# A change to a kernel

A Trainium2 kernel in raw Bass. Each change is traced through the code before it is run; then its result is given, and at the end why.

## The inputs

From the reference program:

~~~python
kernel_name = 'mk_adaln_ffn_d2_seqx_r4_a8d78d'
~~~

The reference program's inputs, by name, type and shape:

~~~text
x: float32 [8, 512, 256]
itok_B_0_3: int32 [8]
itok_B_0_8: int32 [8]
L0_cond_lora_A: float32 [4, 16, 256]
L0_cond_lora_B: float32 [4, 256, 16]
L0_cond_lang_embed: float32 [4, 256]
L0_ffn_clip_x: float32 [1]
L0_ffn_clip_down: float32 [1]
L0_ffn_w_gate: float32 [704, 256]
L0_ffn_w_up: float32 [704, 256]
L0_ffn_w_down: float32 [256, 704]
L1_cond_W1: float32 [10, 256, 64]
L1_cond_b1: float32 [10, 64]
L1_cond_W2: float32 [10, 64, 256]
L1_cond_b2: float32 [10, 256]
L1_cond_gamma: float32 [10, 256]
L1_cond_beta: float32 [10, 256]
L1_ffn_Wr: float32 [256, 9]
L1_ffn_Wg: float32 [9, 256, 704]
L1_ffn_Wu: float32 [9, 256, 704]
L1_ffn_Wd: float32 [9, 704, 256]
~~~

## The kernel

This version passes the check below. Parts that the changes do not touch are left out, as marked.

~~~python
from contextlib import ExitStack
import concourse.bass as bass
from concourse import mybir
P = 128
T = 4096
H = 256
I = 704
NB = 8
# ... lines 9 to 19 stand in the diff
ALU = mybir.AluOpType
# ... lines 21 to 23 left out
I32 = mybir.dt.int32
F16 = mybir.dt.float16
AX = mybir.AxisListType.X
# ... lines 27 to 31 left out
SLOT = 6 * H
SOLO = 5
LOW = 2 * 32 + 2 + P
AHEAD = 6
def build_program(nc, xT, id0, id1, low, clips, wg, wu, wd, W1, b1, W2, b2, gam, bet,
                  LT, Wr, Wg, Wu, Wd, out):
    ctx = ExitStack()
    with ctx:
        Xs = nc.dram_tensor("rows", (ROWS, PAY), F32, kind="Internal").ap()
        big = ctx.enter_context(nc.sbuf_tensor("big", [P, E * EW], F32))
        small = ctx.enter_context(nc.sbuf_tensor("small", [P, 14000], F32))
        ps = ctx.enter_context(nc.psum_tensor("ps", [P, 8, 512], F32))
# ... lines 44 to 46 left out
        def carve(base, at, shape, dt=F32):
            n = 1
            for s in shape:
                n *= s
            words = n if dt not in (BF16, F16) else (n + 1) // 2
            v = base[:, at[0]:at[0] + words]
            at[0] += words
            if dt != F32:
                v = v.bitcast(dt)
            if dt in (BF16, F16):
                v = v[:, 0:n]
            if len(shape) == 2:
                v = v.rearrange("p (a b) -> p a b", a=shape[0])
            if len(shape) == 3:
                v = v.rearrange("p (a b c) -> p a b c", a=shape[0], b=shape[1])
            return v
# ... lines 63 to 70 left out
        base = carve(small, a, [E])
# ... lines 72 to 74 left out
        first_silu = carve(small, a, [2])
# ... lines 76 to 82 stand in the diff
        ids = carve(small, a, [16], I32)
        cl = carve(small, a, [2])
        sig = carve(small, a, [2])
        sc = carve(small, a, [16])
# ... lines 87 to 95 left out
        padT = carve(small, a, [PAY])
# ... lines 97 to 102 left out
        perm = carve(small, a, [E + 1])
        permI = carve(small, a, [E], I32)
        io9 = carve(small, a, [E])
        xsc = carve(small, a, [8])
# ... lines 107 to 114 stand in the diff
        xin = carve(big, [3456], [NB, 2, 512])
        al = [1400]
        LA = carve(big, al, [NB, LOW])
# ... lines 118 to 133 left out
        hq = carve(big, a7, [2, 6, 256], BF16)
# ... lines 135 to 137 left out
        hT1 = carve(small, a, [2, 256])
# ... lines 139 to 142 left out
        rstd = [carve(small, a, [2, 2]) for _ in range(2)]
        pay_at = a[0]
        pay = [carve(small, a, [4, PAY]) for _ in range(4)]
        Lg, Eq, L2, pos = [carve(small, a, [4, E]) for _ in range(4)]
        ohF = carve(small, a, [8 * E])
        df = carve(small, a, [4])
# ... lines 149 to 157 stand in the diff
        TG = carve(small, a, [NB, P + 2 * EC])
        bWr = carve(small, a, [NB * E])
        W2G = carve(small, a, [NB * EC])
# ... lines 161 to 167 stand in the diff
        assert al[0] <= 1400
        a = [common]
        ag = [common]
        hTE = [carve(small, ag, [11, P], F16) for _ in range(2)]
# ... lines 172 to 178 left out
        U = [carve(small, a, [TILES]) for _ in range(3)]
        assert a[0] <= pay_at
        xs = [carve(small, a, [PAY]) for _ in range(5)]
        xh = [carve(small, a, [2, H], F16) for _ in range(2)]
        xsT = [carve(small, a, [4, P], F16) for _ in range(2)]
        hid = [carve(small, a, [I]) for _ in range(2)]
# ... lines 185 to 191 stand in the diff
        raw8 = carve(small, a, [SLOT])
        assert a[0] <= 14000, a
        eb = [3 * EW + 6 * SLOT]
        hTEe = [carve(big, eb, [11, P], F16) for _ in range(3)]
        xse = [carve(big, eb, [PAY]) for _ in range(5)]
        xhe = [carve(big, eb, [2, H], F16) for _ in range(2)]
        xsTe = [carve(big, eb, [4, P], F16) for _ in range(2)]
        hide = [carve(big, eb, [I]) for _ in range(2)]
# ... lines 200 to 206 stand in the diff
            return lambda t: (first if t < SOLO else later)[t % len(later)]
        hB = bigf[:, 0:8 * 3072].rearrange("p (b c n) -> p b c n", b=8, c=6)
        cT = bigf[:, 8 * 3072:8 * 3072 + 8192].rearrange("p (b c) -> p b c", b=8)
        stage = bigf[:, 8 * EW:8 * EW + 4352]
        stg = stage[:, 0:1536].rearrange("p (c n) -> p c n", c=6)
        stu = stage[:, 1536:3072].rearrange("p (c n) -> p c n", c=6)
# ... lines 213 to 227 stand in the diff
                self.e, self.seen, self.n = e, {}, {}
            def wait_ge(self, name, value):
                if value > self.seen.get(name, 0):
                    self.seen[name] = value
                    self.e.wait_ge(S[name], value)
            def up(self, name):
                self.n[name] = self.n.get(name, 0) + 1
                return self.n[name]
        POOL_ONES, POOL_NEG, POOL_PAD, POOL_ID, POOL_IDH, POOL_TG = 3, 6, 20, 21, 22, 25
# ... lines 237 to 241 left out
        def use(s, ring):
            return s // ring + 1
# ... lines 244 to 246 left out
        def batch(of, b):
            if 0 <= b < NB:
                of(b)
        def hq_after(s):
            return 2 * (s + 1) if s < EARLY else EARLY + s + 1
# ... lines 252 to 267 left out
        load_at = {t: t - 5 for t in range(SOLO + 2, TILES)}
# ... lines 269 to 277 left out
        def halves_out(n):
# ... lines 279 to 281 left out
            hi, lo = bigf[:, o:o + w], bigf[:, o + w:o + 2 * w]
# ... lines 283 to 303 left out
        def bc9(v, inner):
            return v.rearrange("p (a n) -> p a n", a=1).to_broadcast([P, E, E]) if inner else v.rearrange(
                "p (n a) -> p n a", a=1).to_broadcast([P, E, E])
        def turned(j, k):
            return ps[:, (2 if j == 2 else 6) + k, :].bitcast(BF16)
        psx = ps[:, 4, :].bitcast(F16)
        def gated_chunk(c0, n):
            return ps[:, 5 if c0 < 5 else 6 if c0 < 8 else 4, :].bitcast(F16)[:, P * ((c0 - 5) % 3 if c0 >= 5 else c0):][:, 0:P * n]
# ... lines 312 to 318 stand in the diff
        a72 = step9.rearrange("p (a n) -> p a n", a=1).to_broadcast([P, TILES, E])
# ... lines 320 to 326 stand in the diff
        @block.sync
        def _(e):
# ... lines 329 to 361 left out
            def store_x1(s):
                w.wait_ge("x1", s + 1)
# ... lines 364 to 378 stand in the diff
                if n < AHEAD:
# ... lines 380 to 388 stand in the diff
                if j < 2:
                    e.dma_start(v, (Wg, Wu)[j][x_].rearrange("a p n -> p (a n)")).then_inc(s, 16)
                else:
                    v3 = v.rearrange("p (c n) -> p c n", c=6)
# ... lines 393 to 414 stand in the diff
                w.wait_ge("dn", t - 2)
                if t >= SOLO:
                    w.wait_ge("oneof", 1)
                e.dma_start_transpose(out=hTE_(t), in_=hh_(t)).then_inc(S[f"hT{t % 3}"], 16)
            e.dma_start(ids[0:1, 0:8], id0).then_inc(S["ids"], 16)
            e.dma_start(ids[0:1, 8:16], id1).then_inc(S["ids"], 16)
# ... lines 421 to 428 left out
            e.dma_start(std, wd.rearrange("(c p) i -> p c i", p=P)).then_inc(S["wd"], 16)
# ... lines 430 to 432 left out
                load_xk(s)
# ... lines 434 to 461 stand in the diff
                        load_piece(n + 3)
                for n in pieces(t - 2):
                    if 3 * E - 3 <= n < 3 * E - 1:
# ... lines 465 to 473 stand in the diff
                    load_piece(3 * E - 3)
            w.wait_ge("add1", 16 * (TILES // 2))
            w.wait_ge("add0", 16 * (TILES // 2))
# ... lines 477 to 484 stand in the diff
            off = {}
# ... lines 486 to 492 left out
            def keep_busy(n, bank):
                for _ in range(n):
                    e.matmul(ps[:, bank, :], onesb, onesb.rearrange("p (a n) -> p a n", a=1).to_broadcast([P, 4, P]), start=True, stop=True)
# ... lines 496 to 504 left out
            def expand(b):
# ... lines 506 to 511 left out
                m.then_inc(S["pc"], 1)
            def across(sc_value):
                w.wait_ge("sc", sc_value)
                w.wait_ge("const", POOL_PAD)
                w.wait_ge("wev", 2)
                e.matmul(ps[:, 7, 0:P], onesf, spread, start=True, stop=True).then_inc(S["par"], 1)
# ... lines 518 to 523 stand in the diff
                    o = 9 * t if t < 4 else 64
                    for u in range(min(t + 1, 4)):
# ... lines 526 to 531 stand in the diff
                w.wait_ge("rg", RG_ALL)
                w.wait_ge("const", POOL_TG)
# ... lines 534 to 717 left out
            for b in range(NB + 1):
# ... lines 719 to 726 left out
                if b < NB:
                    keep_busy(3, 0)
                step(adapter_in, 2 * b + 1)
                step(logits_and_rows, 2 * b + 1)
# ... lines 731 to 737 stand in the diff
# ... lines 738 to 742 left out
            for t in range(TILES + 3):
# ... lines 744 to 749 left out
                if 3 <= t <= TILES:
# ... lines 751 to 756 stand in the diff
# ... lines 757 to 765 left out
        def _(e):
# ... lines 767 to 831 left out
            def piece_sum(n):
                w.wait_ge(*in_after(n))
                if n == 0:
                    w.wait_ge("hq", hq_after(ST - 1))
                if n >= 9:
                    w.wait_ge("lo", n - 2 if n >= 3 * E - 3 else AHEAD)
                e.activation(halves_out(n)[0], slot_in(n), ACT.Square, accum_out=col(wsum, n)).then_inc(S["hsum"], 1)
# ... lines 839 to 844 stand in the diff
                w.wait_ge(f"xs{t % 5}", 16 * use(t, 5))
                w.wait_ge("xp", t - 1)
                e.activation(xh_(t)[:, 0, :], xs_(t)[:, 0:H], ACT.Copy).then_inc(S["xhi"], 1)
            def silu(t):
                w.wait_ge("gate", t + 1)
# ... lines 850 to 960 left out
        def _(e):
            w = Once(e)
            placed = {}
            def quantise_w(j):
                st, sem, n, qb = ((stg, "wg", 6, qg), (stu, "wu", 6, qg), (std, "wd", 2, qd))[j]
# ... lines 966 to 990 left out
                e.tensor_reduce(sc[:, at_:at_ + 1], parts, AX, ALU.max).then_inc(S["sc"], 1)
                w.wait_ge("sc", w.up("sc"))
                w.wait_ge("const", POOL_ID)
                e.tensor_scalar(spread, ident, sc[:, at_:at_ + 1], None, ALU.mult).then_inc(S["sc"], 1)
                w.up("sc")
                w.wait_ge("par", n + 1)
                e.tensor_reduce(sc[:, at_ + 1:at_ + 2], ps[:, 7, 0:P], AX, ALU.max).then_inc(S["sc"], 1)
                w.wait_ge("sc", w.up("sc"))
                w.wait_ge("sig", 1)
                e.tensor_scalar(sc[:, at_:at_ + 1], sc[:, at_ + 1:at_ + 2], sig[:, n:n + 1], 1.0 / 127.0, ALU.mult, ALU.mult).then_inc(S["sc"], 1)
# ... lines 1001 to 1075 left out
                    e.tensor_scalar(hq[:, s % 2], hB_of(s), MAGIC + 127.0, MAGIC, ALU.min, ALU.subtract).then_inc(S["hq"], 1)
                    w.wait_ge("hq", 2 * s + 1)
                    e.tensor_scalar(hq[:, s % 2], hq[:, s % 2], -128.0, None, ALU.max).then_inc(S["hq"], 1)
                else:
                    w.wait_ge("hu", s - EARLY + 1)
                    e.tensor_scalar(hq[:, s % 2], hq[:, s % 2], 255.0, -128.0, ALU.min, ALU.add).then_inc(S["hq"], 1)
# ... lines 1082 to 1093 left out
                e.tensor_tensor(base, ps[:, 6, 192:201], base, ALU.add).then_inc(S["pos"], 1)
            def gain(s):
                b, r = s // 2, s % 2
                pv = pay[b % 4][:, 2 * r:2 * r + 2, :]
                o = 2 + 2 * r
                w.wait_ge("ad", s + 1)
                w.wait_ge("lgt", b)
                w.wait_ge("sq", s - 1)
# ... lines 1102 to 1109 stand in the diff
            def logits(b):
# ... lines 1111 to 1120 left out
            def affine(s):
                b, r = s // 2, s % 2
                pv = pay[b % 4][:, 2 * r:2 * r + 2, :]
# ... lines 1124 to 1131 left out
                e.tensor_reduce(m1, Lg, AX, ALU.max).then_inc(S["rt"], 1)
                w.wait_ge("rt", w.up("rt"))
                e.tensor_tensor(Eq, Lg, bc(m1), ALU.is_equal).then_inc(S["rt"], 1)
                w.wait_ge("rt", w.up("rt"))
                e.tensor_tensor(Eq, Eq, D4, ALU.mult).then_inc(S["rt"], 1)
                w.wait_ge("rt", w.up("rt"))
                e.tensor_reduce(k1, Eq, AX, ALU.max).then_inc(S["rt"], 1)
                w.wait_ge("rt", w.up("rt"))
                e.tensor_tensor(oh1, D4, bc(k1), ALU.is_equal).then_inc(S["rt"], 1)
                w.wait_ge("rt", w.up("rt"))
                e.scalar_tensor_tensor(L2, oh1, -3.0e38, Lg, ALU.mult, ALU.add).then_inc(S["rt"], 1)
                placed["L2"] = w.up("rt")
                w.wait_ge("rt", placed["L2"])
                e.tensor_reduce(m2, L2, AX, ALU.max).then_inc(S["rt"], 1)
# ... lines 1146 to 1149 left out
                e.tensor_tensor(Eq, L2, bc(m2), ALU.is_equal).then_inc(S["rt"], 1)
                w.wait_ge("rt", w.up("rt"))
                e.tensor_tensor(Eq, Eq, D4, ALU.mult).then_inc(S["rt"], 1)
                w.wait_ge("rt", w.up("rt"))
                e.tensor_reduce(k2, Eq, AX, ALU.max).then_inc(S["rt"], 1)
                w.wait_ge("rt", w.up("rt"))
                e.tensor_tensor(oh2, D4, bc(k2), ALU.is_equal).then_inc(S["rt"], 1)
# ... lines 1157 to 1159 left out
            def payload(b):
                pv = pay[b % 4]
                w.wait_ge("ex", b + 1)
                e.tensor_scalar(ws, exd, 1.0, None, ALU.add).then_inc(S["rt"], 1)
                m_ws = w.up("rt")
                w.wait_ge("place", b + 1)
                e.tensor_tensor(poh.rearrange("p (k t n) -> p k t n", k=2, t=4), ohF.rearrange("p (k t n) -> p k t n", k=2, t=4),
                                pos.rearrange("p (a t) n -> p a t n", a=1).to_broadcast([P, 2, 4, E]), ALU.mult).then_inc(S["rt"], 1)
                m_poh = w.up("rt")
                w.wait_ge("rt", m_ws)
# ... lines 1170 to 1186 stand in the diff
                w.wait_ge("pm", w.up("pm"))
                e.scalar_tensor_tensor(key, key, 16.0, D4[:, 0, :], ALU.mult, ALU.add).then_inc(S["pm"], 1)
                w.wait_ge("pm", w.up("pm"))
                e.tensor_tensor(cmp9, bc9(key, True), bc9(key, False), ALU.is_gt).then_inc(S["pm"], 1)
                w.wait_ge("pm", w.up("pm"))
                e.tensor_reduce(key, cmp9, AX, ALU.add).then_inc(S["pm"], 1)
                w.wait_ge("pm", w.up("pm"))
                e.tensor_tensor(hot9, bc9(key, True), bc9(io9, False), ALU.is_equal).then_inc(S["pm"], 1)
                w.wait_ge("pm", w.up("pm"))
                e.tensor_tensor(cmp9, hot9, bc9(io9, True), ALU.mult).then_inc(S["pm"], 1)
                w.wait_ge("pm", w.up("pm"))
                e.tensor_reduce(perm[:, 0:E], cmp9, AX, ALU.add).then_inc(S["pm"], 1)
                w.wait_ge("pm", w.up("pm"))
                e.tensor_copy(permI, perm[:, 0:E]).then_inc(S["perm"], 1)
            def first_tiles():
                e.tensor_scalar(row5, perm[:, 0:1], float(REG), None, ALU.mult).then_inc(S["pm"], 1)
# ... lines 1203 to 1209 stand in the diff
                w.wait_ge("htopp", n + 1)
                e.tensor_scalar(un.bitcast(I32), top(n).bitcast(I32), 1, EXPO, ALU.logical_shift_right, ALU.bitwise_and).then_inc(S["hsc"], 1)
                w.wait_ge("hsc", w.up("hsc"))
                e.tensor_scalar(un, un, 2.0 ** -113, 2.0 ** 49, ALU.max, ALU.mult).then_inc(S["hsc"], 1)
                w.wait_ge("hsc", w.up("hsc"))
# ... lines 1215 to 1217 left out
                    e.tensor_scalar(col(wunx, n), un, xsc[:, 4:5], None, ALU.mult).then_inc(S["hsc"], 1)
                    w.up("hsc")
            def piece_lo(n, part):
                pw = PW[n % 3]
                hi, lo = halves_out(n)
# ... lines 1223 to 1234 left out
                e.scalar_tensor_tensor(U[j][:, t0:TILES], one_of[:, t0:TILES, k], src, U[j][:, t0:TILES], ALU.mult, ALU.add).then_inc(S["U"], 1)
            def table_counts():
                e.tensor_tensor(cnt, base, RB, ALU.subtract).then_inc(S["tb"], 1)
# ... lines 1238 to 1241 left out
                e.tensor_scalar(tmp, cnt, 1.0 / 128, 127.0 / 256, ALU.mult, ALU.add).then_inc(S["tb"], 1)
                w.wait_ge("tb", w.up("tb"))
                e.tensor_scalar(nt, tmp, MAGIC, MAGIC, ALU.add, ALU.subtract).then_inc(S["tb"], 1)
                m = w.up("tb")
                e.tensor_tensor(step9, perm[:, 1:E + 1], perm[:, 0:E], ALU.subtract).then_inc(S["tb"], 1)
                m_step = w.up("tb")
                w.wait_ge("tb", m)
                e.tensor_tensor(srt9, hot9, bc9(nt, True), ALU.mult).then_inc(S["tb"], 1)
                w.wait_ge("tb", w.up("tb"))
                e.tensor_reduce(nts, srt9, AX, ALU.add).then_inc(S["tb"], 1)
                m = w.up("tb")
                w.wait_ge("tb", m_step)
                e.tensor_scalar(step9, step9, float(REG), None, ALU.mult).then_inc(S["tb"], 1)
                m_step = w.up("tb")
                w.wait_ge("tb", m_step)
                e.scalar_tensor_tensor(step9, nts, -128.0, step9, ALU.mult, ALU.add).then_inc(S["tb"], 1)
                placed["step9"] = w.up("tb")
                e.tensor_tensor_scan(cum, one9, nts, 0.0, ALU.mult, ALU.add).then_inc(S["tb"], 1)
                placed["cum"] = w.up("tb")
            def table_rows():
                w.wait_ge("tb", placed["cum"])
                e.tensor_tensor(GE, i72, c72, ALU.is_ge).then_inc(S["tb"], 1)
                w.wait_ge("tb", w.up("tb"))
                w.wait_ge("tb", placed["step9"])
                e.tensor_tensor(GA, GE, a72, ALU.mult).then_inc(S["tb"], 1)
                w.wait_ge("tb", w.up("tb"))
                e.tensor_reduce(r72, GA, AX, ALU.add).then_inc(S["tb"], 1)
# ... lines 1269 to 1277 stand in the diff
                w.wait_ge("tb", w.up("tb"))
                e.tensor_scalar(d72[:, 0:1], e72[:, 0:1], float(E), None, ALU.is_equal)
                e.tensor_tensor(d72[:, 1:TILES], e72[:, 1:TILES], e72[:, 0:TILES - 1], ALU.subtract).then_inc(S["tb"], 1)
                w.wait_ge("tb", w.up("tb"))
                e.tensor_scalar(e72, e72, float(E - 1), float(2 * EW), ALU.min, ALU.mult).then_inc(S["tb"], 1)
                w.wait_ge("tb", w.up("tb"))
                e.tensor_copy(offI, e72).then_inc(S["offI"], 1)
                e.tensor_copy(turnI, d72).then_inc(S["turnI"], 1)
            def table_scales():
# ... lines 1287 to 1295 left out
                e.tensor_tensor(xh_(t)[:, 1, :], xs_(t)[:, 0:H], xh_(t)[:, 0, :], ALU.subtract).then_inc(S["xlo"], 1)
# ... lines 1297 to 1299 left out
                e.tensor_copy(xsT_(t), psx[:, 0:4 * P].rearrange("p (k n) -> p k n", k=4)).then_inc(S["xsT"], 1)
# ... lines 1301 to 1314 left out
                e.scalar_tensor_tensor(v, ps[:, 2:4, 0:352], factor(t, 1), v, ALU.mult, ALU.mult).then_inc(S["hid"], 1)
# ... lines 1316 to 1319 left out
                e.tensor_scalar(c[:, 1:2].bitcast(I32), c[:, 0:1].bitcast(I32), EXPO, None, ALU.bitwise_and).then_inc(S["hsc2"], 1)
                w.wait_ge("hsc2", 3 * t + 1)
                e.tensor_scalar(c[:, 1:2], c[:, 1:2], 2.0 ** -100, 2.0 ** -14, ALU.max, ALU.mult).then_inc(S["hsc2"], 1)
# ... lines 1323 to 1336 left out
                e.tensor_scalar(yw_(t), ps[:, down_bank(t), 0:H], wt_(t)[:, 3:4], factor(t, 2), ALU.mult, ALU.mult).then_inc(S["yw"], 1)
# ... lines 1338 to 1362 left out
            for n in range(6 * NB):
                b, c = divmod(n, 6)
                s = n % 4
# ... lines 1366 to 1373 stand in the diff
                if n >= 2 and (c == 4 if n + 1 > 6 * NB - 2 else c % 2):
# ... lines 1375 to 1383 left out
            for b in range(-1, NB):
# ... lines 1385 to 1396 left out
                batch(logits, b - 1)
                batch(first_choice, b - 1)
                step(clip_h, 2 * b + 2)
                batch(second_choice, b - 1)
                step(gain, 2 * b)
# ... lines 1402 to 1411 stand in the diff
            piece_scale(1)
# ... lines 1413 to 1417 left out
            affine(ST - 1)
            positions(last)
            payload(last)
# ... lines 1421 to 1431 stand in the diff
                if t == TILES:
# ... lines 1433 to 1451 left out
                    evac_gated(t - 2)
# ... lines 1453 to 1459 stand in the diff
        @block.gpsimd
        def _(e):
            w = Once(e)
            loose = dict(channel_multiplier=0, allow_small_or_imprecise_dtypes=True)
            def products(n):
# ... lines 1465 to 1500 stand in the diff
                if t >= SOLO:
                    w.wait_ge("turnI", 1)
                    w.wait_ge(f"add{t % 2}", 16 * use(t - 2, 2))
                    v = e.value_load(turnI[0:1, t:t + 1], min_val=0, max_val=E + 1)
                    with e.If_ne(e.to_reg(v), 0):
                        e.wait_ge(S[f"add{(t - 1) % 2}"], 16 * use(t - 1, 2))
# ... lines 1507 to 1519 stand in the diff
            e.memset(onesb, 1.0).then_inc(S["const"], 1)
            e.memset(onesf, 1.0).then_inc(S["const"], 1)
# ... lines 1522 to 1528 stand in the diff
            e.affine_select(out=tri, in_=tri, compare_op=ALU.is_ge, fill=1.0, base=0, pattern=[[-1, P]],
                            channel_multiplier=1).then_inc(S["const"], 1)
            e.iota(D4, [[0, 4], [-1, E]], base=E, **loose).then_inc(S["const"], 1)
            e.iota(RB, [[REG, E]], base=0, **loose).then_inc(S["const"], 1)
            e.iota(base, [[REG, E]], base=0, **loose).then_inc(S["const"], 1)
            e.iota(io9, [[1, E]], base=0, **loose).then_inc(S["const"], 1)
# ... lines 1535 to 1543 stand in the diff
            e.tensor_copy(TG[:, :, EC:EC + P], ident.rearrange("p (a n) -> p a n", a=1).to_broadcast([P, NB, P])).then_inc(S["const"], 1)
            e.memset(TG[:, :, E:EC], -1.0 / H).then_inc(S["const"], 1)
            e.memset(TG[:, :, EC + P + E:], -1.0 / H).then_inc(S["const"], 1)
            w.wait_ge("ids", 32)
            w.wait_ge("in0", 32)
            for b in range(NB):
                v = e.value_load(ids[0:1, 8 + b:9 + b], min_val=0, max_val=9)
                e.dma_start(LTs[:, b:b + 1, :], LT[bass.ds(v, 1)].rearrange("a p k -> p a k")).then_inc(S["lt"], 16)
            for n in range(0, 6 * NB, 2):
                products(n)
            power(0)
# ... lines 1555 to 1567 stand in the diff
# ... lines 1568 to 1624 left out
~~~

## The check

Each version is built for the chip and then run in the instruction-level simulator with its race detector on. The run must end, and the outputs must be finite and agree with the reference within bounds. A version can fail by a data race, a semaphore race, a deadlock, NaN or inf, wrong values, a read of memory that it has not written, or a refusal by the build. The simulator fills memory that was never written with NaN and refuses most reads of bytes that still belong to an earlier tile. The race detector takes semaphore waits and drains, with what follows from them, as order. Queue order serves between TensorE's matmuls and transposes, except in the row-tile case below; on another engine it does not order a compute instruction's write after an earlier compute instruction's read, whatever the distance. It also counts as data races, when nothing orders them, two engines on one PSUM bank and 32-partition quadrant, reads included; two matmuls from different row tiles of one tiling mode into one bank and quadrant; and two Pool instructions in which different Q7 cores both read or both write the same 16 partitions, the cores being counted from each operand's start partition. A wait on an engine's compute instruction covers its earlier compute instructions. Most reads of SBUF or PSUM bytes last written under another tensor's name are refused, padding included.

## Change 1, to the kernel above

~~~diff
--- before.py
+++ after.py
@@ -9,11 +9,12 @@
 E = 9
 REG = T + P
 TILES = T * 2 // P + E - 1
-DUMMY = E * REG
-SPARE = 8
-ROWS = DUMMY + SPARE * P
-PADS = 16 * (2 + SPARE)
-PAY = 260
+NONE = E * REG
+ROWS = T + P
+PADS = 16 * 3
+PAY = 259
+PAIRS = T * 2 // P
+PER_128 = 1.5 * 2.0 ** 30
 EC = E + 1
 EW = 4 * I + 6 * H
 MAGIC = 12582912.0
@@ -76,7 +77,7 @@
         first_exp = carve(small, a, [1])
         io72 = carve(small, a, [TILES])
         offI = carve(small, a, [TILES], I32)
-        rowI = carve(small, a, [TILES], I32)
+        IT = carve(small, a, [TILES], I32)
         turnI = carve(small, a, [TILES], I32)
         rowF = carve(small, a, [TILES])
         slotF = carve(small, a, [TILES])
@@ -107,8 +108,14 @@
         spread = carve(small, a, [P])
         identh = carve(small, a, [P], F16)
         row5 = carve(small, a, [1])
-        tok4 = carve(small, a, [4])
-        baseI = carve(small, a, [E], I32)
+        absent = carve(small, a, [1])
+        ioP = carve(small, a, [P])
+        value = carve(small, a, [PAIRS // 2])
+        q16 = carve(small, a, [PAIRS], F16)
+        r16 = carve(small, a, [TILES], F16)
+        pk = [carve(small, a, [8]) for _ in range(2)]
+        near, q128, slot8 = [carve(small, a, [8]) for _ in range(3)]
+        it5 = [carve(small, a, [SOLO]) for _ in range(4)]
         common = a[0] = a[0] + -a[0] % 8
         a = [common]
         a[0] += 2048
@@ -149,9 +156,7 @@
         exd = carve(small, a, [4])
         poh = carve(small, a, [8 * E])
         m1, k1, m2, k2, ws, rws = [carve(small, a, [4]) for _ in range(6)]
-        pk = carve(small, a, [8])
         OH = carve(small, a, [2, 36], BF16)
-        posI = [carve(small, a, [2, 4], I32) for _ in range(4)]
         cmp9, hot9 = [carve(small, a, [E, E]) for _ in range(2)]
         a[0] = max(a[0], stages_end)
         xk = carve(small, a, [2, 512])
@@ -161,7 +166,6 @@
         eps2 = carve(small, a, [2])
         gb = carve(small, a, [2, 32])
         assert a[0] <= 14000, a
-        padB = carve(big, [24000], [PAY])
         al = [0]
         GT, BW = [carve(big, al, [NB, 2, E]) for _ in range(2)]
         LTs = carve(big, al, [NB, 134])
@@ -185,7 +189,7 @@
         hh = [carve(small, a, [2 * I], F16) for _ in range(2)] + [carve(small, [wd_at], [2 * I], F16)]
         yw = [carve(small, a, [H]) for _ in range(3)]
         wt = [carve(small, a, [4]) for _ in range(9)]
-        tok = [carve(small, a, [1], I32) for _ in range(9)]
+        it72 = [carve(small, a, [TILES - SOLO]) for _ in range(4)]
         hc = [carve(small, a, [4]) for _ in range(4)]
         a[0] += -a[0] % 8
         hTE.append(carve(small, a, [11, P], F16))
@@ -200,7 +204,6 @@
         hhe = [carve(big, eb, [2 * I], F16) for _ in range(3)]
         yw_e = [carve(big, eb, [H]) for _ in range(3)]
         wte = [carve(big, eb, [4]) for _ in range(9)]
-        toke = [carve(big, eb, [1], I32) for _ in range(9)]
         hce = [carve(big, eb, [4]) for _ in range(4)]
         assert eb[0] <= 7 * EW + 1536
         def early(first, later):
@@ -213,15 +216,17 @@
         std = bigf[:, 32768:32768 + 1408].rearrange("p (c n) -> p c n", c=2)
         qg = stage[:, 3072:3072 + 768].bitcast(BF16).rearrange("p (c n) -> p c n", c=6)
         qd = stage[:, 0:704].bitcast(BF16).rearrange("p (c n) -> p c n", c=2)
+        lohot = carve(big, [8 * EW], [PAIRS, P], F16)
+        hot72 = carve(big, [2 * EW], [PAIRS, TILES], F16)
+        hot5 = carve(big, [2 * EW + PAIRS * TILES // 2], [48, SOLO], F16)
         stage_bf = stage[:, 0:768].bitcast(BF16)
-        names = ("const edge ids wg wu wr wd clip gb lt pad baseI par rgp xbp wt pt pc gu pd px hd ad rk htopp xp gate up dn "
+        names = ("const edge ids wg wu wr wd clip gb lt pad par rgp xbp wt pt pc gu pd px hd ad rk htopp xp gate up dn "
                  "gt tT cT wev sig xm sil ub w2g hy hu x1 relu sq bsc ex w2s hsum hhi xhi sg ha hhi2 "
                  "wq mx rg sc cs xb xq prod prodp hmx dg one hq x1T yl vpe g rstd aff lgt rt df oh place pos route "
-                 "pm perm first tb rowI slotF offI turnI oneof U hsc lo xlo xsT hid hsc2 hlo2 yw wc w "
-                 "pad0 pad1 add0 add1 xk0 xk1 xst0 xst1 xst2 par0 par1 par2 hT0 hT1 hT2 xs0 xs1 xs2 xs3 xs4 "
+                 "pm perm first tb slotF offI turnI oneof U hsc lo xlo xsT hid hsc2 hlo2 yw wc w "
+                 "pq lh hot slots ix it st0 st1 st2 st3 add0 add1 xk0 xk1 xst0 xst1 xst2 par0 par1 par2 hT0 hT1 hT2 xs0 xs1 xs2 xs3 xs4 "
                  "tgh tgl gvs gvv hl0 hl1 hl2 hl3").split()
         names += [f"in{b}" for b in range(NB)] + [f"hp{n}" for n in range(AHEAD)]
-        names += [f"sc{b}{t}" for b in range(4) for t in range(4)]
         S = {n: ctx.enter_context(nc.semaphore("s_" + n)) for n in names}
         class Once:
             def __init__(self, e):
@@ -312,7 +317,6 @@
         def down_bank(t):
             return {TILES - 2: 0, TILES - 1: 2}.get(t, 7)
         oh1, oh2 = [ohF[:, 36 * k:36 * k + 36].rearrange("p (t n) -> p t n", t=4) for k in range(2)]
-        posIf = [v.rearrange("p k t -> p (k t)") for v in posI]
         cnt, nt, cum, step9, one9, tmp, nts = tt9
         e72, r72, d72 = t72
         c72 = cum.rearrange("p (a n) -> p a n", a=1).to_broadcast([P, TILES, E])
@@ -320,7 +324,7 @@
         i72 = io72.rearrange("p (t a) -> p t a", a=1).to_broadcast([P, TILES, E])
         rest = slice(SOLO, TILES)
         xs_, xh_, xsT_, hid_, hh_, hTE_ = early(xse, xs), early(xhe, xh), early(xsTe, xsT), early(hide, hid), early(hhe, hh), early(hTEe, hTE)
-        yw_, wt_, tok_, hc_of = early(yw_e, yw), early(wte, wt), early(toke, tok), early(hce, hc)
+        yw_, wt_, hc_of = early(yw_e, yw), early(wte, wt), early(hce, hc)
         ST = 16
         last = NB - 1
         block = ctx.enter_context(nc.Block())
@@ -364,15 +368,10 @@
                 e.dma_start(out[256 * s:256 * s + 256, :].rearrange("(t p) n -> p t n", p=P),
                             x1[:, s % 3, :].rearrange("p (t n) -> p t n", t=2)).then_inc(S[f"xst{s % 3}"], 16)
             ranked = {}
-            def wait_scattered(b):
-                for t in range(4):
-                    w.wait_ge(f"sc{b % 4}{t}", 32 * use(b, 4))
-            def wait_rows():
-                w.wait_ge("pad", PADS)
-                w.wait_ge("pad0", 80)
-                w.wait_ge("pad1", 64)
-                for b in range(last - 3, last + 1):
-                    wait_scattered(b)
+            def store_rows(b):
+                w.wait_ge("route", b + 1)
+                w.wait_ge("aff", 2 * b + 2)
+                e.dma_start(Xs[512 * b:512 * b + 512, :].rearrange("(t p) n -> p t n", p=P), pay[b % 4]).then_inc(S[f"st{b % 4}"], 16)
             def load_piece(n):
                 k, j = divmod(n, 3)
                 w.wait_ge("perm", 1)
@@ -380,9 +379,11 @@
                     w.wait_ge("hq", hq_after(ST - 1))
                 elif k < E - 1:
                     w.wait_ge("lo", n - 2 if n >= AHEAD + 3 else 0)
+                    w.wait_ge("slots", 2)
                 else:
                     w.wait_ge("lo", n if j else 0)
-                    wait_rows()
+                    for b in range(last - 3, last + 1):
+                        w.wait_ge(f"st{b % 4}", 16 * use(b, 4))
                 if k not in ranked:
                     ranked[k] = e.value_load(permI[0:1, k:k + 1], min_val=0, max_val=E - 1)
                 x_, v, s = bass.ds(ranked[k], 1), slot_in(n), S[in_after(n)[0]]
@@ -393,22 +394,6 @@
                     e.dma_start(v3[:, 0:5, :], Wd[x_, 0:640].rearrange("a (c p) n -> p (a c) n", p=P)).then_inc(s, 16)
                     e.dma_start(v3[0:64, 5, :], Wd[x_, 640:704].rearrange("a p n -> p (a n)")).then_inc(s, 16)
                     e.dma_start(v3[64:128, 5, :], Wd[x_, 640:704].rearrange("a p n -> p (a n)")).then_inc(s, 16)
-            def load_rows(t):
-                if t < SOLO:
-                    w.wait_ge("first", 1)
-                    w.wait_ge("hq", hq_after(ST - 1))
-                    w.wait_ge("pd", ST)
-                    lb = 4 if t == 0 else 5
-                    for b in range(lb - 3, lb + 1):
-                        wait_scattered(b)
-                else:
-                    w.wait_ge("rowI", 1)
-                    wait_rows()
-                    if t >= SOLO + 5:
-                        w.wait_ge("xlo", t - 4)
-                        w.wait_ge("wc", 4 * (t - 4))
-                v = e.value_load(rowI[0:1, t:t + 1], min_val=0, max_val=ROWS - P)
-                e.dma_start(xs_(t), Xs[bass.ds(v, P), :]).then_inc(S[f"xs{t % 5}"], 16)
             def turn_hid(t):
                 w.wait_ge("hhi2", t + 1)
                 w.wait_ge("hlo2", t + 1)
@@ -434,28 +419,24 @@
             w.wait_ge("const", POOL_PAD)
             for k in range(2):
                 e.dma_start(out[T + P * k:T + P * k + P, :], padT[:, 0:H]).then_inc(S["pad"], 16)
-            for k in range(SPARE):
-                r = DUMMY + P * k
-                e.dma_start(Xs[r:r + P, :], (padT, padB)[k % 2]).then_inc(S["pad"], 16)
+            e.dma_start(Xs[T:T + P, :], padT).then_inc(S["pad"], 16)
             for i in range(2, ST):
                 load_xk(i)
                 if i >= 6 and i % 2 == 0:
                     load_l1(i // 2)
                 store_x1(i - 2)
+                if i % 2 == 0 and i >= 6:
+                    store_rows((i - 6) // 2)
+            store_rows(5)
             load_piece(0)
             load_piece(1)
             store_x1(ST - 2)
             store_x1(ST - 1)
             load_piece(2)
-            load_rows(0)
+            store_rows(6)
             load_piece(3)
-            for t in range(1, SOLO):
-                load_rows(t)
             load_piece(4)
-            w.wait_ge("baseI", 1)
-            for x in range(E):
-                v = e.value_load(baseI[0:1, x:x + 1], min_val=0, max_val=DUMMY - P)
-                e.dma_start(Xs[bass.ds(v, P), :], padT).then_inc(S[f"pad{x % 2}"], 16)
+            store_rows(last)
             for t in range(TILES + 3):
                 for n in pieces(t - 3):
                     if AHEAD <= n and n + 3 < 3 * E - 3:
@@ -465,9 +446,6 @@
                         load_piece(n + 1)
                 if 0 <= t - 1 < TILES - BY_PE:
                     turn_hid(t - 1)
-                for u in range(SOLO, TILES):
-                    if load_at[u] == t:
-                        load_rows(u)
                 if 2 <= t <= SOLO:
                     load_piece(t + 3)
                 if t == SOLO:
@@ -477,8 +455,6 @@
             for s in range(ST - 3, ST):
                 w.wait_ge(f"xst{s % 3}", 16 * use(s, 3))
             w.wait_ge("pad", PADS)
-            w.wait_ge("pad0", 80)
-            w.wait_ge("pad1", 64)
         @block.tensor
         def _(e):
             w = Once(e)
@@ -518,6 +494,8 @@
             def rank(b):
                 oh = OH[:, b % 2, :]
                 w.wait_ge("pos", b)
+                if b == last:
+                    w.wait_ge("it", 1)
                 w.wait_ge("xb", XB_UN)
                 w.wait_ge("oh", b + 1)
                 for t in range(5):
@@ -526,6 +504,21 @@
                         m = e.matmul(ps[:, 6, 128 + o:128 + o + 9], tri if u == t else onesb, oh[:, 9 * u:9 * u + 9],
                                      start=(u == 0), stop=(u == min(t, 3)))
                 m.then_inc(S["rk"], 1)
+            def slots_first():
+                w.wait_ge("hot", 1)
+                w.wait_ge("lh", 6)
+                w.wait_ge("pos", NB - 1)
+                for i in range(48):
+                    m = e.matmul(ps[:, 6, 256:256 + SOLO], lohot[:, i, :], hot5[:, i, :], start=(i == 0), stop=(i == 47))
+                m.then_inc(S["slots"], 1)
+            def slots_rest():
+                w.wait_ge("lh", NB)
+                w.wait_ge("pos", NB)
+                for k in range(2):
+                    w.wait_ge("hot", k + 2)
+                    for i in range(32 * k, 32 * k + 32):
+                        m = e.matmul(ps[:, 6, 256:256 + TILES - SOLO], lohot[:, i, :], hot72[:, i, SOLO:TILES], start=(i == 0), stop=(i == PAIRS - 1))
+                m.then_inc(S["slots"], 1)
             def logits_and_rows(s):
                 b = s // 2
                 w.wait_ge("sq", s - 1)
@@ -731,7 +724,7 @@
                 step(adapter_out, 2 * b)
             keep_busy(12, 0)
             piece_top(0)
-            keep_busy(6, 0)
+            slots_first()
             piece_top(1)
             keep_busy(10, 0)
             rank(last)
@@ -751,6 +744,8 @@
                     down(t - 3)
                 if 0 < t < TILES:
                     proj(t, 1)
+                if t == 1:
+                    slots_rest()
                 if t == TILES - 1:
                     turn_gated_hi(TILES - 2)
                     turn_gated_lo(TILES - 2)
@@ -839,6 +834,8 @@
                 w.wait_ge("hsum", 2 * n + 1)
                 e.activation(col(wsb, n), col(wsum, n), ACT.Copy).then_inc(S["hsum"], 1)
             def piece_hi(n):
+                if n >= 6:
+                    w.wait_ge("slots", 2)
                 w.wait_ge("hsc", sc_after(n))
                 e.activation(halves_out(n)[0], slot_in(n), ACT.Copy, scale=col(wsc, n)).then_inc(S["hhi"], 1)
             def x_hi(t):
@@ -1102,8 +1099,7 @@
                 e.tensor_copy(yl[:, r, :, :], ps[:, o:o + 2, P:P + EC]).then_inc(S["yl"], 1)
                 w.wait_ge("yl", s + 1)
                 w.wait_ge(f"par{b % 3}", 96 * use(b, 3))
-                for t in range(4):
-                    w.wait_ge(f"sc{b % 4}{t}", 32 * (b // 4))
+                w.wait_ge(f"st{b % 4}", 16 * (b // 4))
                 for t in range(2):
                     m = e.scalar_tensor_tensor(halves(pv[:, t, 0:H]), psC(s, t), yl[:, r, t, E:EC], halves(gS[:, b % 3, :]), ALU.add, ALU.mult)
                 m.then_inc(S["g"], 1)
@@ -1170,17 +1166,41 @@
                 e.reciprocal(rws, ws).then_inc(S["rt"], 1)
                 m_rws = w.up("rt")
                 w.wait_ge("rt", m_poh)
-                e.tensor_reduce(pk, poh.rearrange("p (a n) -> p a n", n=E), AX, ALU.add).then_inc(S["rt"], 1)
+                w.wait_ge("pq", 4 * b - 4)
+                e.tensor_reduce(pk[b % 2], poh.rearrange("p (a n) -> p a n", n=E), AX, ALU.add).then_inc(S["rt"], 1)
                 m_pk = w.up("rt")
                 w.wait_ge("rt", m_rws)
-                for t in range(4):
-                    w.wait_ge(f"sc{b % 4}{t}", 32 * (b // 4))
+                w.wait_ge(f"st{b % 4}", 16 * (b // 4))
                 e.tensor_tensor(pv[:, :, 257], exd, rws, ALU.mult)
-                e.tensor_scalar(pv[:, :, 259].bitcast(I32), tok4, float(4 * P * b), None, ALU.add)
+                e.tensor_copy(pv[:, :, 256], rws)
                 w.wait_ge("rt", m_pk)
-                e.tensor_copy(posIf[b % 4], pk)
-                e.tensor_copy(pv[:, :, 256], rws)
-                e.tensor_copy(pv[:, :, 258], pk[:, 0:4]).then_inc(S["route"], 1)
+                e.tensor_copy(pv[:, :, 258], pk[b % 2][:, 0:4]).then_inc(S["route"], 1)
+            def same_tile(out_, q_, r_, m, n):
+                e.tensor_tensor(out_, q_.rearrange("p (i a) -> p i a", a=1).to_broadcast([P, m, n]),
+                                r_.rearrange("p (a t) -> p a t", a=1).to_broadcast([P, m, n]), ALU.is_equal).then_inc(S["hot"], 1)
+            def hot_first():
+                w.wait_ge("first", 1)
+                w.wait_ge("lh", 6)
+                same_tile(hot5, q16[:, 0:48], r16[:, 0:SOLO], 48, SOLO)
+            def hot_rest():
+                w.wait_ge("slotF", 1)
+                w.wait_ge("lh", NB)
+                for k in range(2):
+                    same_tile(hot72[:, 32 * k:32 * k + 32, :], q16[:, 32 * k:32 * k + 32], r16, 32, TILES)
+            def rest_rows():
+                token_rows(2, SOLO, TILES - SOLO, it72)
+            def token_rows(k, at_, n, tmp):
+                v, low_, none_, both = tmp
+                w.wait_ge("slots", k)
+                w.wait_ge("const", POOL_PAD)
+                e.tensor_copy(v, ps[:, 6, 256:256 + n]).then_inc(S["ix"], 1)
+                w.wait_ge("ix", w.up("ix"))
+                e.scalar_tensor_tensor(low_, v, 0.0, v, ALU.is_gt, ALU.subtract)
+                e.tensor_scalar(none_, v, 0.0, absent, ALU.is_equal, ALU.mult).then_inc(S["ix"], 1)
+                w.wait_ge("ix", w.up("ix"))
+                e.tensor_tensor(both, none_, low_, ALU.subtract).then_inc(S["ix"], 1)
+                w.wait_ge("ix", w.up("ix"))
+                e.tensor_scalar(IT[:, at_:at_ + n], both, float(T // 2), None, ALU.add).then_inc(S["it"], 1)
             def order_experts():
                 w.wait_ge("pos", 6)
                 e.tensor_tensor(key, base, RB, ALU.subtract).then_inc(S["pm"], 1)
@@ -1203,7 +1223,7 @@
                 w.wait_ge("pm", w.up("pm"))
                 e.tensor_scalar(rowF[:, 0:SOLO], io72[:, 0:SOLO], 128.0, row5, ALU.mult, ALU.add).then_inc(S["pm"], 1)
                 w.wait_ge("pm", w.up("pm"))
-                e.tensor_copy(rowI[:, 0:SOLO], rowF[:, 0:SOLO])
+                e.tensor_scalar(r16[:, 0:SOLO], rowF[:, 0:SOLO], 1.0 / 128, None, ALU.mult)
                 e.tensor_scalar(slotF[:, 0:SOLO], rowF[:, 0:SOLO], pcol, None, ALU.add).then_inc(S["first"], 1)
             def piece_scale(n):
                 un = col(wun, n)
@@ -1269,9 +1289,9 @@
                 w.wait_ge("tb", w.up("tb"))
                 e.scalar_tensor_tensor(r72, io72, 128.0, r72, ALU.mult, ALU.add).then_inc(S["tb"], 1)
                 w.wait_ge("tb", w.up("tb"))
-                e.tensor_scalar(rowF[:, rest], r72[:, rest], row5, float(ROWS - P), ALU.add, ALU.min).then_inc(S["tb"], 1)
+                e.tensor_scalar(rowF[:, rest], r72[:, rest], row5, float(NONE), ALU.add, ALU.min).then_inc(S["tb"], 1)
                 w.wait_ge("tb", w.up("tb"))
-                e.tensor_copy(rowI[:, rest], rowF[:, rest]).then_inc(S["rowI"], 1)
+                e.tensor_scalar(r16[:, rest], rowF[:, rest], 1.0 / 128, None, ALU.mult)
                 e.tensor_scalar(slotF[:, rest], rowF[:, rest], pcol, None, ALU.add).then_inc(S["slotF"], 1)
             def table_experts():
                 e.tensor_reduce(e72, GE, AX, ALU.add).then_inc(S["tb"], 1)
@@ -1366,8 +1386,6 @@
                 if n % 2:
                     w.wait_ge("sil", n + 1)
                     w.wait_ge("gu", n + 1)
-                    if b == last:
-                        w.wait_ge("pad", PADS)
                     e.scalar_tensor_tensor(hB[:, b, c, :], ps[:, 4 + s, :], cs[:, 1, c:c + 1], sgb[:, s, :], ALU.mult, ALU.mult).then_inc(S["prod"], 1)
                 if c == 0 and b + 1 < NB:
                     clip_x(b + 1)
@@ -1402,10 +1420,12 @@
             affine(ST - 3)
             gain(ST - 1)
             positions(last - 1)
+            hot_first()
             variance(last)
             payload(last - 1)
             affine(2 * last - 2)
             piece_scale(0)
+            token_rows(1, 0, SOLO, it5)
             logits(last)
             first_choice(last)
             second_choice(last)
@@ -1421,11 +1441,10 @@
             affine(ST - 2)
             piece_scale(2)
             w.wait_ge("pos", NB)
-            e.tensor_copy(baseI, base).then_inc(S["baseI"], 1)
             piece_lo(2, (0, 1))
             w.wait_ge("route", NB)
             w.wait_ge("ad", ST)
-            chunks = (table_counts, table_rows, table_experts, table_scales)
+            chunks = ((table_counts, table_rows, hot_rest), (rest_rows, table_experts), (table_scales,))
             for t in range(TILES + 3):
                 if 0 <= t - 1 < TILES:
                     times(t - 1)
@@ -1453,7 +1472,8 @@
                 for n in pieces(t - 1):
                     piece_scale(n)
                 if t < len(chunks):
-                    chunks[t]()
+                    for part in chunks[t]:
+                        part()
                 for n in range(3, 3 * E):
                     if max(begin[n] + 1, len(chunks) - 1) == t:
                         unscale(n)
@@ -1465,36 +1485,56 @@
                 b, c = divmod(n, 6)
                 w.wait_ge("ub", n // 2 + 1)
                 w.wait_ge("sil", n + 1)
-                if b == last:
-                    w.wait_ge("pad", PADS)
                 e.tensor_tensor(hB[:, b, c, :], ub[:, (n // 2) % 2, :], sgb[:, n % 4, :], ALU.mult).then_inc(S["prodp"], 1)
             def power(b):
                 w.wait_ge("vpe", b + 1)
                 w.wait_ge("aff", 2 * b - 2)
                 w.wait_ge("lgt", b - 1)
                 e.tensor_tensor(rstd[b % 2], vpe, mhalf, ALU.pow).then_inc(S["rstd"], 1)
-            def scatter(b, half):
+            def slot_hot(b):
                 w.wait_ge("route", b + 1)
-                w.wait_ge("aff", 2 * b + 2 - half)
-                for t in range(2 * half, 2 * half + 2):
-                    for k in range(2):
-                        e.indirect_dma_start(out=Xs[:, :], out_offset=bass.IndirectOffsetOnAxis(ap=posI[b % 4][:, k, t:t + 1], axis=0),
-                                             in_=pay[b % 4][:, t, :], in_offset=None).then_inc(S[f"sc{b % 4}{t}"], 16)
+                w.wait_ge("const", POOL_PAD)
+                w.wait_ge("lh", b)
+                e.tensor_scalar(near, pk[b % 2], -63.5, PER_128, ALU.add, ALU.add).then_inc(S["pq"], 1)
+                w.wait_ge("pq", 4 * b + 1)
+                e.tensor_scalar(q128, near, PER_128, None, ALU.subtract).then_inc(S["pq"], 1)
+                w.wait_ge("pq", 4 * b + 2)
+                e.tensor_scalar(q16[:, 8 * b:8 * b + 8], q128, 1.0 / 128, None, ALU.mult).then_inc(S["pq"], 1)
+                e.tensor_tensor(slot8, pk[b % 2], q128, ALU.subtract).then_inc(S["pq"], 1)
+                w.wait_ge("pq", 4 * b + 4)
+                for i in range(8):
+                    m = e.tensor_scalar(lohot[:, 8 * b + i, :], ioP, slot8[:, i:i + 1], value[:, 4 * b + i % 4:4 * b + i % 4 + 1], ALU.is_equal, ALU.mult)
+                m.then_inc(S["lh"], 1)
+            def gather(t):
+                if t < SOLO:
+                    w.wait_ge("first", 1)
+                    w.wait_ge("it", 1)
+                    w.wait_ge("hq", hq_after(ST - 1))
+                    w.wait_ge("pd", ST)
+                    for b in range(2, 6):
+                        w.wait_ge(f"st{b % 4}", 16 * use(b, 4))
+                else:
+                    w.wait_ge("it", 2)
+                    for b in range(4, NB):
+                        w.wait_ge(f"st{b % 4}", 16 * use(b, 4))
+                    if t >= SOLO + 5:
+                        w.wait_ge("xlo", t - 4)
+                        w.wait_ge("wc", 3 * (t - 4))
+                w.wait_ge("pad", PADS)
+                e.indirect_dma_start(out=xs_(t), out_offset=None, in_=Xs[:, :],
+                                     in_offset=bass.IndirectOffsetOnAxis(ap=IT[:, t:t + 1], axis=0)).then_inc(S[f"xs{t % 5}"], 16)
             def side(t):
                 x_, w_ = xs_(t), wt_(t)
                 w.wait_ge(f"xs{t % 5}", 16 * use(t, 5))
-                if t >= 9:
-                    w.wait_ge(f"add{(t - 9) % 2}", 16 * use(t - 9, 2))
-                e.tensor_copy(tok_(t), x_[:, 259:260].bitcast(I32)).then_inc(S["wc"], 1)
                 w.wait_ge("yw", t - 8)
                 w.wait_ge("first" if t < SOLO else "slotF", 1)
                 e.tensor_scalar(w_[:, 0:1], x_[:, 258:259], slotF[:, t:t + 1], 1.0, ALU.is_equal, ALU.subtract).then_inc(S["wc"], 1)
-                w.wait_ge("wc", 4 * t + 2)
+                w.wait_ge("wc", 3 * t + 1)
                 e.tensor_scalar(w_[:, 1:2], w_[:, 0:1], x_[:, 257:258], None, ALU.mult).then_inc(S["wc"], 1)
                 e.tensor_scalar(w_[:, 2:3], w_[:, 0:1], 1.0, x_[:, 256:257], ALU.add, ALU.mult).then_inc(S["wc"], 1)
             def weigh(t):
                 w_ = wt_(t)
-                w.wait_ge("wc", 4 * t + 4)
+                w.wait_ge("wc", 3 * t + 3)
                 w.wait_ge("hsc2", 3 * t + 3)
                 e.tensor_scalar(w_[:, 3:4], w_[:, 2:3], w_[:, 1:2], hc_of(t)[:, 1:2], ALU.subtract, ALU.mult).then_inc(S["w"], 1)
             def add_rows(t):
@@ -1507,13 +1547,10 @@
                 w.wait_ge("yw", t + 1)
                 for s in range(ST - 3, ST):
                     w.wait_ge(f"xst{s % 3}", 16 * use(s, 3))
-                if t >= SOLO:
-                    w.wait_ge("pad", PADS)
-                    w.wait_ge("pad0", 80)
-                    w.wait_ge("pad1", 64)
-                elif t >= 2:
+                w.wait_ge("pad", PADS)
+                if 2 <= t < SOLO:
                     w.wait_ge(f"add{t % 2}", 16 * use(t - 2, 2))
-                e.indirect_dma_start(out=out[:, :], out_offset=bass.IndirectOffsetOnAxis(ap=tok_(t), axis=0),
+                e.indirect_dma_start(out=out[:, :], out_offset=bass.IndirectOffsetOnAxis(ap=IT[:, t:t + 1], axis=0),
                                      in_=yw_(t), in_offset=None, compute_op=ALU.add).then_inc(S[f"add{t % 2}"], 16)
             e.memset(ident, 0.0).then_inc(S["const"], 1)
             e.memset(tri, 0.0).then_inc(S["const"], 1)
@@ -1522,7 +1559,7 @@
             e.memset(mhalf, -0.5).then_inc(S["const"], 1)
             e.memset(negm, 128.0 - MAGIC).then_inc(S["const"], 1)
             e.memset(padT, 0.0).then_inc(S["const"], 1)
-            e.memset(padB, 0.0).then_inc(S["const"], 1)
+            e.iota(ioP, [[1, P]], base=0, **loose).then_inc(S["const"], 1)
             w.wait_ge("const", 8)
             e.affine_select(out=ident, in_=ident, compare_op=ALU.not_equal, fill=1.0, base=0, pattern=[[-1, P]],
                             channel_multiplier=1).then_inc(S["const"], 1)
@@ -1535,9 +1572,10 @@
             e.memset(perm[:, E:E + 1], float(E)).then_inc(S["const"], 1)
             e.iota(io72, [[1, TILES]], base=0, **loose).then_inc(S["const"], 1)
             e.iota(pcol, [[0, 1]], base=0, channel_multiplier=1, allow_small_or_imprecise_dtypes=True).then_inc(S["const"], 1)
-            for k, v in enumerate((padT, padB)):
-                e.iota(v[:, 259:260].bitcast(I32), [[0, 1]], base=T + P * k, channel_multiplier=1).then_inc(S["const"], 1)
-            e.iota(tok4, [[P, 4]], base=0, channel_multiplier=1, allow_small_or_imprecise_dtypes=True).then_inc(S["const"], 1)
+            for k in range(2):
+                e.iota(value[:, 16 * k:16 * k + 16], [[P, 16]], base=k - (1 - k) * T // 2, channel_multiplier=1,
+                       allow_small_or_imprecise_dtypes=True).then_inc(S["const"], 1)
+            e.iota(absent, [[0, 1]], base=T // 2, channel_multiplier=1, allow_small_or_imprecise_dtypes=True).then_inc(S["const"], 1)
             w.wait_ge("const", POOL_PAD)
             e.tensor_copy(identb, ident).then_inc(S["const"], 1)
             e.tensor_copy(identh, ident).then_inc(S["const"], 1)
@@ -1555,13 +1593,19 @@
             for b in range(1, NB + 2):
                 batch(power, b)
                 if b >= 2:
-                    scatter(b - 2, 0)
-                    scatter(b - 2, 1)
+                    slot_hot(b - 2)
+                if b == NB:
+                    for t in range(SOLO):
+                        gather(t)
             side(0)
             side(1)
             for t in range(TILES + 3):
                 if 2 <= t < TILES + 2:
                     weigh(t - 2)
+                if t == 1:
+                    gather(SOLO)
+                if 1 <= t < TILES - 5:
+                    gather(t + 5)
                 if t >= 3:
                     add_rows(t - 3)
                 if t + 2 < TILES:
~~~

### Trace

1. The hunks in order.
   - Constants: `DUMMY`, `SPARE` go; `NONE = E * REG`; `ROWS = T + P`; `PAY` 259; `PADS` 48.
   - Carves: `rowI` becomes `IT`; `tok4`, `baseI`, `posI`, `tok`, `padB` go. New: `absent`, `ioP`, `value`, `q16`, `r16`, two `pk`, `near/q128/slot8`, `it5`, `it72`. `lohot`, `hot72`, `hot5` lie in `big`.
   - Semaphores: `sc*`, `pad0/1`, `baseI`, `rowI` go; `pq lh hot slots ix it st0-3` come.
   - Sync: `store_rows` stores by token; `load_rows` and the region pads go; `load_piece` waits on `slots` and `st`.
   - Tensor: `slots_first`, `slots_rest` in bank 6, columns 256 on; `rank(last)` waits on `it`.
   - Scalar: `piece_hi` waits on `slots`. Vector: `payload`, `same_tile`, `token_rows`, `r16`, chunks.
   - Pool: `slot_hot`, `gather`, three `wc` per tile, `add_rows` indexed by `IT`, new iotas.

2. Do the `const` counts still match? Memsets and `ioP` give 8, the two `affine_select` 10, D4, RB, base, io9 14, perm, io72, pcol 17, two `value` iotas 19, `absent` 20. `POOL_PAD` is 20. Pads: two `out` stores and one `Xs` store, 3 * 16 = 48 = `PADS`.

3. Is the slot split exact? `PER_128` is 1.5 * 2^30, where fp32 spacing is 128. For pk = 128m + r, r - 63.5 lies within ±63.5, so `near` rounds to 128m. `q16` is at most 296 and fp16 holds it. `slot8` is 0..127. `value` is token - 2048 for tokens below 2048 (-2048..-1) and token - 2047 above (1..2048), nonzero and exact in fp16.

4. Does `token_rows` invert that? `low_` = (v > 0) - v, `both` = none - low, plus 2048. v = -2048 gives 0; v = 1 gives 2048; v = 2048 gives 4095; v = 0 gives 2048 + p + 2048 = T + p. All lie below `ROWS` = 4224. The wait values of `ix` run 1, 2, 3, then 4, 5, 6, and follow the writes.

5. Can the first five tiles be decided from six batches? The top expert by then holds at least ceil(6144/9) = 683 pairs, above 640. `hot_first` waits on `lh` 6 and `first`; `r16[:, 0:SOLO]` is written just before the `first` increment. `gather(0..4)` waits for `st` of batches 2..5, whose counts 16, 16, 32, 32 include batches 0 and 1. `store_rows(6)` writes rows 3072 on, while those gathers name tokens below 3072.

6. Are `st` waits ambiguous? Store 6 follows `route` 7, and `payload(6)` waits `st2` for 16 first. Store b + 4 cannot start before store b has been waited for.

7. Bank 6: `slots_first` waits on `pos` 7, after the vector engine's earlier reads there; `rank(last)` waits on `it` 1, after the vector copy of columns 256..260. `slots_rest` waits on `pos` 8. `piece_top` and some bank-6 users are left out. The printed waits order the new accesses.

8. Buffers in `big`: `hot72` spans 2*EW for 2304 words, the third expert's slot. `load_piece` with 2 <= k < E - 1 and `piece_hi` with n >= 6 wait on `slots` 2. `piece_sum` needs the load first. `hot5` follows `hot72` inside an old `hB` block, already clipped.

9. Deadlock? `slots_first` needs `lh` 6, from `slot_hot(5)` at Pool b = 7, before the gathers at b = 8. `gather(0)` needs `it` 1, which follows `slots` 1. `slot_hot(7)` comes after five gathers. `slots_rest` needs `hot` 3 from trip 0 of the vector loop, and `rest_rows` in trip 1 then waits on it. Nothing printed closes a cycle.

10. `pk` ring: `payload(b)` waits `pq` 4b - 4, so `slot_hot(b - 2)` has read its copy. Pool temporaries are reused after `lh` b. `xs` reuse at t = 10 waits `xlo` 6 and `wc` 18, three per tile for six tiles. `side` writes three `wc`, and `weigh` waits 3t + 3. These agree.

11. Now the tail tiles. The old code sent a tile past the last region to `DUMMY + P * k`, and those blocks held `(padT, padB)[k % 2]`, with tokens T + p and T + P + p in turn. The new code clamps: `rowF[:, rest]` is min'ed with `float(NONE)`, so `r16` is 297, which no `q16` reaches. Every such tile gets v = 0 in all partitions and so `IT` = T + p, the same 128 rows of `out` each time.

12. How many such tiles? `TILES` is 72. The used count is the sum of ceil(count/128) over nine experts, 64 plus the rounding gaps. That is 72 only when nearly every expert wastes almost a full tile; around 68 is typical. So two or more trailing tiles, say 68..71, are expected, though the routing itself is not printed.

13. What orders their adds? `add_rows(t)` waits `add{t % 2}` for tile t - 2. Tile t - 1 is waited for only inside `e.If_ne(e.to_reg(v), 0)` on `turnI[t]`. That is `e72[t] - e72[t-1]`, taken before the min with E - 1. Past the last used tile `e72` is E = 9 throughout. With 68 used, `turnI[68]` is nonzero and 68 waits for 67; `turnI[69]` is 9 - 9 = 0, so 69 does not wait for 68.

14. Does another wait cover it? `yw` t + 1 is the producing vector instruction. The `xst` and `pad` waits concern earlier stores. `yw_` has three buffers, so reuse can at most need tile t - 3; that wait is left out. Queue order does not serve: the Trainium skill's DMA page says two DMAs through one engine are not ordered, and that an accumulate reads its destination and writes later, beside any other access of the same bytes.

15. So with `compute_op=ALU.add` tiles 68 and 69 both read and write `out[T:T+128]` unordered. Their addends are zero, since `padT` is zero, so values would hold; the overlap remains. The old alternation of two pad blocks put t and t - 1 on different rows, and t - 2 is waited for. `out[T + P * k]` is still cleared for both k, but the second block is no longer addressed.

16. Do partial tiles share the fault? Absent slots occur in the last tile of an expert; the next tile has a nonzero `turnI` and waits. Tiles within one expert name distinct tokens. Tiles 0..4 are full. Only the trailing empty tiles collide.

17. Weighing: the routing arithmetic, counts, buffer hand-overs and queue order close where printed. The open fault is the pair of consecutive empty tiles adding into the same pad rows with no wait between them. It depends on at least two empty tiles, which the counts make nearly sure. The forecast is a data race on `out`. The doubt is whether the detector follows the rows of an indirect accumulate.

Verdict before the run: it fails with a data race (chance of passing: 21 in 100).

### Result

The version deadlocked.

~~~text
DeadlockException: Deadlock detected!
simulate(): machine quiescent with 12 timeline(s) still parked — deadlock:
  Core 0: PL waits for DVE, DVE waits for PL.
  The program has branches, so an instruction said to be still to come may never run.
  Core 0: PL is stuck at I-22714 (EventSemaphore, just before kernel.py:1493): s_vpe (Sem166) is 7 and must be >= 8. DVE I-20408 (TensorScalarPtr, kernel.py:1083) would add 1, but comes 1 instruction after I-20406, where DVE is stuck.
  Core 0: DVE is stuck at I-20406 (TensorTensor, kernel.py:1179): s_lh (Sem197) is 5 and must be >= 6. PL I-22732 (TensorScalarPtr, kernel.py:1506) would add 1, but comes 14 instructions after I-22714, where PL is stuck; 2 more instructions would add to it.
  Core 0: ACT is stuck at I-18441 (Activation, kernel.py:840): s_hsc (Sem186) is 0 and must be >= 3. DVE I-20425 (TensorScalarPtr, kernel.py:1231) would 
~~~

## Trying a fix

PL and DVE wait for each other. DVE is stuck at I-20406, the `tensor_tensor` of `same_tile` called by `hot_first`: `s_lh` is 5 and must be 6. The sixth `lh` comes from `slot_hot(5)`, which Pool issues at b = 7 only after `power(7)`. PL is stuck there, at I-22714: `s_vpe` is 7 and must be 8. The eighth `vpe` is DVE's I-20408, in `variance(last)`, which the change left behind the new `hot_first()`. ACT waits for a later `s_hsc`; its line is cut. `hot_first()` must follow `variance(last)`; it still precedes `token_rows(1, ...)`, and Pool's order stays. Moving Pool's `slot_hot` would disturb its whole loop. The accumulate overlap of steps 11 to 15 is also mended: tiles above `PAIRS` wait for the tile before.

~~~diff
--- before.py
+++ after.py
@@ -1421,6 +1421,6 @@
             gain(ST - 1)
             positions(last - 1)
+            variance(last)
             hot_first()
-            variance(last)
             payload(last - 1)
             affine(2 * last - 2)
@@ -1549,4 +1549,6 @@
                     w.wait_ge(f"xst{s % 3}", 16 * use(s, 3))
                 w.wait_ge("pad", PADS)
+                if t > PAIRS:
+                    w.wait_ge(f"add{(t - 1) % 2}", 16 * use(t - 1, 2))
                 if 2 <= t < SOLO:
                     w.wait_ge(f"add{t % 2}", 16 * use(t - 2, 2))
~~~

With `vpe` 8 given first, `power(7)` and `slot_hot(5)` can run, so `lh` reaches 6. `slots_first` follows `piece_top(0)`, which `piece_scale(0)` already needed. At least 64 tiles are used, so two neighbouring empty tiles need t above 64; the added wait names an add already issued and closes no cycle. Risk remains in what the deadlock hid: the `slots_rest` handover, and `lohot`, `hot72` and `it72` laid over older buffers with partly unseen readers. Chance of passing: 57 in 100.

The patched version passed the check.

The pass confirms that placing `hot_first()` behind `variance(last)` cures the deadlock; the patched version was not run on a chip. The added `add` wait closes the overlap of steps 11 to 15 by code, but no run tested it alone. It also orders used tiles above `PAIRS`, giving up overlap within an expert. The buffer risks that the try names rested partly on left-out lines.

## Why change 1 failed

The rule is that an engine runs its stream in order, so a wait holds back everything after it. The Trainium skill's PSUM page says that the queues of VectorE and GpSimdE are strict FIFO. The original kernel also put `power` before `scatter`, but the vector engine's printed waits on scatters concerned the batch four earlier, so no printed wait led back.

The second fault, on the pad rows, has its own rule: nothing holds an accumulate's bytes between its read and its write, so an overlapping one needs a wait, or an explicit drain on Pool, that covers the earlier one.

A chip would hang too: the waits are unsatisfiable, and the skill's page on hangs names such dependencies as a cause.

The trace in hindsight. Step 9 went wrong. It says `slots_first` "needs `lh` 6, from `slot_hot(5)` at Pool b = 7" and ends "Nothing printed closes a cycle". It found the right trip but assumed that `slot_hot(5)` was reachable. It did not ask what stands ahead of it in that trip, nor notice that the diff puts `hot_first()` directly before `variance(last)`. Both orders were printed.

Steps 11 to 15, the forecast race on the pad rows, remain a reasoned suspicion: the deadlock came first, and the patched version adds the missing wait in the same patch, so no run shows whether the detector would have reported it. Step 17's call that queue order closes is false for the same reason as step 9. The arithmetic of steps 2 to 5 recounts correctly.

To carry over. When a change adds a wait on one engine for another engine's work, list everything ahead of the producer on its in-order queue, waits included. Then check that none of those waits is met only by instructions behind the new wait, directly or through another engine.
